# Attention weight preparation on GpSimd: the splits of P6 with P2 and of P7 with P4 are done in pairs, and the task lists are reordered to match

A Trainium2 kernel in raw Bass, reviewed for correctness before it was run.

## The reference

~~~python
import numpy as np
import jax
import jax.numpy as jnp
def _softmax(x, axis=-1):
    return jax.nn.softmax(x, axis=axis)
def _gelu(x):
    return jax.nn.gelu(x, approximate=True)
def _silu(x):
    return jax.nn.silu(x)
def _sigmoid(x):
    return jax.nn.sigmoid(x)
def _layernorm(x, axis=-1, eps=1e-05):
    m = jnp.mean(x, axis=axis, keepdims=True)
    v = jnp.var(x, axis=axis, keepdims=True)
    return (x - m) / jnp.sqrt(v + eps)
def _scatter_add(tgt, idx, src, axis=0):
    return tgt.at[idx].add(src)
def _segment_sum(src, seg, n):
    return jax.ops.segment_sum(src, seg, n)
kernel_name = 'mk_prb_d2_jaxref_r8_a6a3e3'
def setup_inputs(seed: int=0):
    np.random.seed(seed)
    _w = jnp.asarray
    def _L0_attn_setup():
        import jax, jax.numpy as jnp
        import numpy as np
        N_STATE = 64
        SEQ_L = 512
        BATCH, HCH = (16, 64)
        DT_MIN, DT_MAX = (0.001, 0.1)
        def _make_DPLR_HiPPO(N):
            P = np.sqrt(1 + 2 * np.arange(N))
            A = P[:, None] * P[None, :]
            A = np.tril(A) - np.diag(np.arange(N))
            nhippo = -A
            p = 0.5 * np.sqrt(2 * np.arange(1, N + 1) + 1.0)
            q = 2 * p
            S = nhippo + p[:, None] * q[None, :]
            Lambda, V = np.linalg.eig(S)
            Vc = V.conj().T
            p_t = Vc @ p
            q_t = Vc @ q.conj()
            return (Lambda, p_t, q_t, Vc)
        def _ri(z):
            return np.stack([z.real, z.imag], axis=-1).astype(np.float32)
        def _cplx(x_ri):
            return x_ri[..., 0] + 1j * x_ri[..., 1]
        def _s4_kernel(Lambda, p, q, B, Ct, step, L):
            Omega = jnp.exp(-2j * jnp.pi * (jnp.arange(L) / L))
            g = 2.0 / step * ((1.0 - Omega) / (1.0 + Omega))
            c = 2.0 / (1.0 + Omega)
            denom = g[:, None] - Lambda[None, :]
            cauchy = lambda v: (v[None, :] / denom).sum(-1)
            k00 = cauchy(Ct.conj() * B)
            k01 = cauchy(Ct.conj() * p)
            k10 = cauchy(q.conj() * B)
            k11 = cauchy(q.conj() * p)
            at_roots = c * (k00 - k01 * (1.0 / (1.0 + k11)) * k10)
            return jnp.fft.ifft(at_roots, L).real
        key = jax.random.key(seed)
        k_u, k_ct, k_b, k_d, k_ls = jax.random.split(key, 5)
        Lambda, p, q, Vc = _make_DPLR_HiPPO(N_STATE)
        u = jax.random.normal(k_u, (BATCH, HCH, SEQ_L), dtype=jnp.float32)
        Ct_ri = jax.random.normal(k_ct, (1, N_STATE, 2), dtype=jnp.float32) / np.sqrt(N_STATE)
        Bp = jax.random.normal(k_b, (N_STATE, 1), dtype=jnp.float32) / np.sqrt(N_STATE)
        D = jax.random.uniform(k_d, (1,), dtype=jnp.float32)
        log_step = jax.random.uniform(k_ls, (1,), dtype=jnp.float32, minval=np.log(DT_MIN), maxval=np.log(DT_MAX))
        return {'u': u, 'Lambda_ri': jnp.asarray(_ri(Lambda)), 'p_ri': jnp.asarray(_ri(p)), 'q_ri': jnp.asarray(_ri(q)), 'Vc_ri': jnp.asarray(_ri(Vc)), 'Ct_ri': Ct_ri, 'Bp': Bp, 'D': D, 'log_step': log_step}
    _L0_attn_in = _L0_attn_setup()
    def _L0_ffn_setup():
        import jax, jax.numpy as jnp
        import numpy as np
        D_MODEL = 512
        D_FF = 1376
        key = jax.random.key(seed)
        k1, k2, k3, k4 = jax.random.split(key, 4)
        x = jax.random.normal(k1, (2, 256, D_MODEL), dtype=jnp.float32)
        W_gate = jax.random.normal(k2, (D_FF, D_MODEL), dtype=jnp.float32) * D_MODEL ** (-0.5)
        W_up = jax.random.normal(k3, (D_FF, D_MODEL), dtype=jnp.float32) * D_MODEL ** (-0.5)
        W_down = jax.random.normal(k4, (D_MODEL, D_FF), dtype=jnp.float32) * D_FF ** (-0.5)
        return {'x': x, 'W_gate': W_gate, 'W_up': W_up, 'W_down': W_down}
    _L0_ffn_in = _L0_ffn_setup()
    def _L1_attn_setup():
        import jax, jax.numpy as jnp
        import numpy as np
        H = 32
        DN = 128
        DR = 64
        DV = 128
        DQ = DN + DR
        HID = 512
        NEG_INF = -1e+30
        key = jax.random.key(seed)
        k0, k1, k2, k3 = jax.random.split(key, 4)
        B, S = (4, 128)
        hidden_states = jax.random.normal(k0, (B, S, HID), dtype=jnp.float32)
        wq = jax.random.normal(k1, (HID, H * DQ), dtype=jnp.float32) * 0.02
        wkv = jax.random.normal(k2, (HID, H * (DN + DV) + DR), dtype=jnp.float32) * 0.02
        wo = jax.random.normal(k3, (H * DV, HID), dtype=jnp.float32) * 0.02
        return {'hidden_states': hidden_states, 'wq': wq, 'wkv': wkv, 'wo': wo}
    _L1_attn_in = _L1_attn_setup()
    def _L1_ffn_setup():
        import jax, jax.numpy as jnp
        import numpy as np
        B, S, D, O, E, R = (4, 256, 512, 512, 8, 16)
        SCALING = 32.0 / 16.0
        MAX_THRESHOLD = 0.125
        key = jax.random.key(seed)
        ks = jax.random.split(key, 8)
        return {'x': jax.random.normal(ks[0], (B, S, D), jnp.float32), 'W_base': jax.random.normal(ks[1], (O, D), jnp.float32) * (1.0 / np.sqrt(D)), 'b_base': jax.random.normal(ks[2], (O,), jnp.float32) * 0.02, 'W_gate': jax.random.normal(ks[3], (E, D), jnp.float32) * (1.0 / np.sqrt(D)), 'W_thr': jax.random.normal(ks[4], (D,), jnp.float32) * (1.0 / np.sqrt(D)), 'b_thr': jax.random.normal(ks[5], (1,), jnp.float32) * 0.02, 'A_w': jax.random.normal(ks[6], (E, R, D), jnp.float32) * (1.0 / np.sqrt(D)), 'B_w': jax.random.normal(ks[7], (E, O, R), jnp.float32) * (1.0 / np.sqrt(R))}
    _L1_ffn_in = _L1_ffn_setup()
    _d = {'L0_attn_u': _L0_attn_in['u'], 'L0_attn_Lambda_ri': _L0_attn_in['Lambda_ri'], 'L0_attn_p_ri': _L0_attn_in['p_ri'], 'L0_attn_q_ri': _L0_attn_in['q_ri'], 'L0_attn_Vc_ri': _L0_attn_in['Vc_ri'], 'L0_attn_Ct_ri': _L0_attn_in['Ct_ri'], 'L0_attn_Bp': _L0_attn_in['Bp'], 'L0_attn_D': _L0_attn_in['D'], 'L0_attn_log_step': _L0_attn_in['log_step'], 'L0_ffn_W_gate': _L0_ffn_in['W_gate'], 'L0_ffn_W_up': _L0_ffn_in['W_up'], 'L0_ffn_W_down': _L0_ffn_in['W_down'], 'L1_attn_wq': _L1_attn_in['wq'], 'L1_attn_wkv': _L1_attn_in['wkv'], 'L1_attn_wo': _L1_attn_in['wo'], 'L1_ffn_W_base': _L1_ffn_in['W_base'], 'L1_ffn_b_base': _L1_ffn_in['b_base'], 'L1_ffn_W_gate': _L1_ffn_in['W_gate'], 'L1_ffn_W_thr': _L1_ffn_in['W_thr'], 'L1_ffn_b_thr': _L1_ffn_in['b_thr'], 'L1_ffn_A_w': _L1_ffn_in['A_w'], 'L1_ffn_B_w': _L1_ffn_in['B_w']}
    _x0 = _d['L0_attn_u']
    _d['L0_attn_u'] = jax.random.normal(jax.random.fold_in(jax.random.key(seed), 1), (4, 256, 512), dtype=_x0.dtype)
    del _x0
    return _d
def reference(L0_attn_u, L0_attn_Lambda_ri, L0_attn_p_ri, L0_attn_q_ri, L0_attn_Vc_ri, L0_attn_Ct_ri, L0_attn_Bp, L0_attn_D, L0_attn_log_step, L0_ffn_W_gate, L0_ffn_W_up, L0_ffn_W_down, L1_attn_wq, L1_attn_wkv, L1_attn_wo, L1_ffn_W_base, L1_ffn_b_base, L1_ffn_W_gate, L1_ffn_W_thr, L1_ffn_b_thr, L1_ffn_A_w, L1_ffn_B_w):
    def _L0_attn_ref(u, Lambda_ri, p_ri, q_ri, Vc_ri, Ct_ri, Bp, D, log_step):
        import jax, jax.numpy as jnp
        import numpy as np
        N_STATE = 64
        SEQ_L = 512
        BATCH, HCH = (16, 64)
        DT_MIN, DT_MAX = (0.001, 0.1)
        def _make_DPLR_HiPPO(N):
            P = np.sqrt(1 + 2 * np.arange(N))
            A = P[:, None] * P[None, :]
            A = np.tril(A) - np.diag(np.arange(N))
            nhippo = -A
            p = 0.5 * np.sqrt(2 * np.arange(1, N + 1) + 1.0)
            q = 2 * p
            S = nhippo + p[:, None] * q[None, :]
            Lambda, V = np.linalg.eig(S)
            Vc = V.conj().T
            p_t = Vc @ p
            q_t = Vc @ q.conj()
            return (Lambda, p_t, q_t, Vc)
        def _ri(z):
            return np.stack([z.real, z.imag], axis=-1).astype(np.float32)
        def _cplx(x_ri):
            return x_ri[..., 0] + 1j * x_ri[..., 1]
        def _s4_kernel(Lambda, p, q, B, Ct, step, L):
            Omega = jnp.exp(-2j * jnp.pi * (jnp.arange(L) / L))
            g = 2.0 / step * ((1.0 - Omega) / (1.0 + Omega))
            c = 2.0 / (1.0 + Omega)
            denom = g[:, None] - Lambda[None, :]
            cauchy = lambda v: (v[None, :] / denom).sum(-1)
            k00 = cauchy(Ct.conj() * B)
            k01 = cauchy(Ct.conj() * p)
            k10 = cauchy(q.conj() * B)
            k11 = cauchy(q.conj() * p)
            at_roots = c * (k00 - k01 * (1.0 / (1.0 + k11)) * k10)
            return jnp.fft.ifft(at_roots, L).real
        L = u.shape[-1]
        Lambda = _cplx(Lambda_ri)
        p = _cplx(p_ri)
        q = _cplx(q_ri)
        Vc = _cplx(Vc_ri)
        Ct = _cplx(Ct_ri).reshape(-1)
        B = (Vc @ Bp.astype(Vc.dtype)).reshape(-1)
        step = jnp.exp(log_step)[0]
        K = _s4_kernel(Lambda, p, q, B, Ct, step, L).astype(u.dtype)
        n = 2 * L
        y = jnp.fft.irfft(jnp.fft.rfft(u, n=n) * jnp.fft.rfft(K, n=n), n=n)[..., :L]
        return y + D[0] * u
    def _L0_ffn_ref(x, W_gate, W_up, W_down):
        import jax, jax.numpy as jnp
        import numpy as np
        D_MODEL = 512
        D_FF = 1376
        out_shape = x.shape[:-1] + (W_down.shape[0],)
        xf = x.reshape(-1, x.shape[-1])
        up = jnp.einsum('td,fd->tf', xf, W_up)
        gate = jax.nn.silu(jnp.einsum('td,fd->tf', xf, W_gate))
        h = gate * up
        y = jnp.einsum('tf,df->td', h, W_down)
        return y.reshape(out_shape)
    def _L1_attn_ref(hidden_states, wq, wkv, wo):
        import jax, jax.numpy as jnp
        import numpy as np
        H = 32
        DN = 128
        DR = 64
        DV = 128
        DQ = DN + DR
        HID = 512
        NEG_INF = -1e+30
        B, S, D = hidden_states.shape
        q = jnp.einsum('bsd,de->bse', hidden_states, wq).reshape(B, S, H, DQ)
        kv = jnp.einsum('bsd,de->bse', hidden_states, wkv)
        k = kv[..., :H * DN].reshape(B, S, H, DN)
        v = kv[..., H * DN:H * (DN + DV)].reshape(B, S, H, DV)
        scale = DQ ** (-0.5)
        scores = jnp.einsum('bqhd,bkhd->bhqk', q[..., :DN], k) * scale
        causal = jnp.tril(jnp.ones((S, S), dtype=bool))
        scores = jnp.where(causal[None, None], scores, NEG_INF)
        probs = jax.nn.softmax(scores, axis=-1)
        attn = jnp.einsum('bhqk,bkhd->bqhd', probs, v).reshape(B, S, H * DV)
        return jnp.einsum('bse,ed->bsd', attn, wo)
    def _L1_ffn_ref(x, W_base, b_base, W_gate, W_thr, b_thr, A_w, B_w):
        import jax, jax.numpy as jnp
        import numpy as np
        B, S, D, O, E, R = (4, 256, 512, 512, 8, 16)
        SCALING = 32.0 / 16.0
        MAX_THRESHOLD = 0.125
        base = jnp.einsum('bsd,od->bso', x, W_base) + b_base
        xf = x.reshape(-1, D)
        gate = jax.nn.softmax(xf @ W_gate.T, axis=-1)
        thr = jax.nn.sigmoid(xf @ W_thr + b_thr[0]) * MAX_THRESHOLD
        adapted = gate - thr[:, None]
        selected = (adapted >= 0).astype(x.dtype)
        w = adapted * selected
        wsum = jnp.sum(w, axis=-1, keepdims=True)
        wsum = jnp.where(wsum == 0, jnp.ones_like(wsum), wsum)
        w = w / wsum
        h = jnp.einsum('nd,erd->ner', xf, A_w)
        moe = jnp.einsum('ner,ne,eor->no', h, w, B_w) * SCALING
        return base + moe.reshape(base.shape)
    x = L0_attn_u
    xn = _layernorm(x, axis=-1)
    x = x + _L0_attn_ref(xn, L0_attn_Lambda_ri, L0_attn_p_ri, L0_attn_q_ri, L0_attn_Vc_ri, L0_attn_Ct_ri, L0_attn_Bp, L0_attn_D, L0_attn_log_step) + _L0_ffn_ref(xn, L0_ffn_W_gate, L0_ffn_W_up, L0_ffn_W_down)
    xn = _layernorm(x, axis=-1)
    x = x + _L1_attn_ref(xn, L1_attn_wq, L1_attn_wkv, L1_attn_wo) + _L1_ffn_ref(xn, L1_ffn_W_base, L1_ffn_b_base, L1_ffn_W_gate, L1_ffn_W_thr, L1_ffn_b_thr, L1_ffn_A_w, L1_ffn_B_w)
    return x
_drawn_inputs = setup_inputs
def setup_inputs(seed=0):
    import zlib
    import numpy as np
    out = dict(_drawn_inputs(seed))
    spreads = {}
    factors = {'L0_attn_Lambda_ri': 8.0,
     'L0_attn_p_ri': 8.0,
     'L0_attn_q_ri': 8.0,
     'L0_attn_Vc_ri': 8.0,
     'L0_attn_Ct_ri': 8.0,
     'L0_attn_Bp': 8.0,
     'L1_attn_wq': 8.0,
     'L1_ffn_b_base': 6.463}
    for name, (base, spread) in spreads.items():
        noise = np.random.default_rng([zlib.crc32(name.encode()), seed]).standard_normal(out[name].shape)
        drawn = base * np.exp(spread * noise) if base else spread * noise
        out[name] = jnp.asarray(drawn.astype(out[name].dtype))
    for name, factor in factors.items():
        out[name] = (out[name] * factor).astype(out[name].dtype)
    return out
~~~

## The kernel before

This version passed the check below.

Parts that the change does not touch are left out, as marked.

~~~python
from contextlib import ExitStack
import concourse.bass as bass
from concourse import mybir
P = 128
F32 = mybir.dt.float32
F32R = mybir.dt.float32r
ALU = mybir.AluOpType
ACT = mybir.ActivationFunctionType
AX_X = mybir.AxisListType.X
BATCH, SEQ, DM = 4, 256, 512
TOK = BATCH * SEQ
NT = TOK // P
KD = DM // P
HALF = TOK // 2
TH = NT // 2
FF = 1376
NF = (FF + P - 1) // P
NS = 64
ND = 3
PAIR_TILES = 2 * ND
FT = KD // 2
HEADS, DH = 32, 128
QK_SCALE = float(192) ** -0.5
GH = 4
NG = HEADS // GH
PAIRS = GH * BATCH
PAIRED = 2
K_UNIT = 8.0
NE, RANK = 8, 16
ER = NE * RANK
WC = DM + ER + NE + 2
CUT = 384
LINE = 512
EPS = 1e-5
NEG = -1e30
MAX_THRESHOLD, SCALING = 0.125, 2.0
P1, P6, P2, P7, P4, P5, P3 = range(7)
NP = 7
EVACUATED = P2, P4, P5, P3
U2, C11, C11_LO, U3, C21, C21_LO, U4, C22, C22_LO, C12, C12_LO = range(1, 12)
NM = 11
LAST_VALUES = P1, P6, P2, P3
LAST_MIXES = {U2: 1, C11: 2, C11_LO: 3, C12: 4, C12_LO: 5}
AHEAD_V = range(BATCH)
HALF_D = DM // 2
BY_DIGIT = {"1": P1, "2": P2, "3": P3, "4": P4, "5": P5, "6": P6, "7": P7}
# ... lines 47 to 55 left out
FIRST = listed("""
    S0 X0 L0.5 R0 D0 D1 Z0
    S1 P0.3 L0.3 X1 P1.1 R1 K2 P1.6 P1.2 Q0.1 L1.2
    S2 H0 T1 X2 P1.7 O0 U1 R2 P1.4 O1
    S3 T2 L1.4 U2 X3 E1 R3 P1.5 D2 D3 Q0.6 Q0.2
    S4 L1.5 O2 T3 U3 X4 R4 M0.2 Q0.7 P1.3 O3
    S5 E3 T4 U4 X5 P2.1 R5 L1.3 K3 P2.6 D4 O4
    S6 T5 U5 X6 R6 Q0.4 P2.2 Z6 M0.4 D5 K4 O5
# ... lines 64 to 73 left out
MIDDLE = listed("""
    S0 X0 D0 D1 H-2 R0 L0.5 P0.3 P1.1 Z0
    S1 X1 W0.0 L0.3 O-2 H-1 K2 P1.6 R1 P1.2 Z1 W0.1
    S2 O-1 W0.2 L1.2 E-1 W0.3 H0 X2 R2 Z2 P1.7 P1.4
    S3 W0.4 X3 O0 L1.4 H1 Q0.1 R3 D2 P1.5 Z3 W0.5
    S4 K3 O1 E1 W0.6 H2 X4 R4 L1.5 Z4 P1.3 P2.1 W0.7 L1.3
    S5 D3 X5 R5 Q0.6 O2 Z5
    S6 H3 Q0.2 M0.2 Q0.7 O3 H4 E3 D4 X6 R6 Q0.4 P2.6 Z6 P2.2 O4
    S7 M0.4 L2.2 P2.7 H5 X7 R7 P2.4 L2.4 Z7 O5 E5 K4 H6 P2.5
    S8 L2.5 X8 R8 P2.3 Z8 P3.1 O6 W1.0
    S9 X9 D5 L2.3 Q0.5 H7 P3.6 W1.1 R9 M0.5 Q0.3 Q1.1 Z9
    S10 O7 H8 M0.3 Q1.6 X10 R10 Z10 Q1.2 M1.2
    S11 E7 Q1.7 K5 W1.2 X11 R11 P3.2 Q1.4 M1.4 Z11 L3.2 W1.3 P3.7 O8 H9 P3.4 Q1.5 L3.4 O9 M1.5 W1.4
    S12 E9 H10 X12 R12 P3.5 Z12
    S13 L3.5 X13 Q1.3 W1.5 R13 D6 O10 W1.6 H11 M1.3 P3.3 P4.1 Z13 L3.3 W1.7 O11 E11
    S14 H12 P4.6 X14 R14 D7 P4.2 O12 Z14
    S15 L4.2 P4.7 H13 X15 R15 P4.4 Z15 L4.4 O13 E13 P4.5
""")
LAST = listed("""
    S0 L0.5 H-2 X0 R0 P0.3 D0 D1 W0.0 Z0 P1.1 L0.3 P1.6
    S1 O-2 H-1 W0.1 X1 R1 Z1
    S2 O-1 K2 E-1 P1.2 W0.2 W0.3 H0 L1.2 P1.7 X2 R2 Z2 P1.4
    S3 D2 O0 W0.4 H1 L1.4 K3 X3 R3 W0.5 W0.6 Z3
    S4 P1.5 L1.5 O1 H2 X4 Q0.1 R4 Z4 E1 P1.3 P2.1 D3
    S5 W0.7 O2 H3 L1.3 X5 R5 Q0.6 Q0.2 Z5
    S6 X6 M0.2 Q0.3 O3 H4 E3 R6 M0.3 P2.6 P2.2 Z6
    S7 O4 H5 L2.2 X7 R7 P2.7 P2.4 Q1.1 Z7 L2.4 O5 Q1.6 D4 E5 D5
    S8 H6 X8 R8 P2.5 Z8 Q1.2
    S9 O6 L2.5 H7 X9 P2.3 M1.2 R9 P3.1 L2.3 Z9 Q1.3 P3.6
    S10 M1.3 O7 E7 H8 P3.2 L3.2 P3.7 X10 R10 P3.4
    S11 O8 H9 L3.4 T10 X11 R11 P3.5 O9 E9 U10 W1.0 W1.1 W1.2
    S12 T11 O10 U11 X12 R12 L3.5 P3.3 O11
    S13 T12 U12 E11 L3.3 X13 R13 W1.3 W1.4
    S14 O12 T13 U13 X14 W1.5 R14 O13 E13
    S15 W1.6 T14 U14 X15 W1.7 R15 W2.0 W2.1 T15 O14 U15 W2.2 O15 E15 W2.3 W2.4 W2.5 W2.6
""")
LAST = LAST + [
    ("W", 2, NT - 1, slice(0, HALF_D)), ("W", 2, NT - 1, slice(HALF_D, DM))]
def adds(steps):
    return [s for s in steps if s[0] == "W"]
def is_long(step):
    return step[0] == "P" and step[2] in EVACUATED or step[0] == "Q" and step[2] in (P4, P5, P3)
def ahead_users(long):
    if long:
        return [("P", 0, i) for i in (P2, P4, P5)]
    return [("V", 0, b) for b in AHEAD_V] + [("P", 0, i) for i in (P1, P6, P7)]
HEAD_BEGIN, HEAD_END = ["scale", "S1", P1, "S3", "S2", P6], [P2, "S4", P7, P4, P5, P3]
def forms(h, *parts):
    return [("form", h, part) for part in parts]
def value_forms(c, *parts):
    return [("wv", c, part) for part in parts]
WO = [("wo", r, h) for r in range(2) for h in range(PAIRED)]
NEXT_HEADS = forms(4, "scale", "S1", P1, "S3", "S2", P6)
SPLITS = (
    value_forms(1, "V1", "V24") + forms(1, P4, P5) + value_forms(1, "VS1", "VS3", "VS2", "V67") + forms(1, P3)
    + value_forms(1, "VS4", "V35") + forms(2, *HEAD_BEGIN) + forms(2, P2, "S4", P7, P4) + WO[0:2] + forms(2, P5, P3)
    + forms(3, *HEAD_BEGIN) + forms(3, P2) + value_forms(0, "V1") + forms(3, "S4", P7, P4, P5, P3)
    + value_forms(0, "V24", "VS1", "VS3", "VS2") + forms(4, *HEAD_BEGIN) + value_forms(0, "V67")
    + forms(4, P2, "S4", P7, P4) + value_forms(0, "VS4", "V35") + forms(4, P5, P3)
    + forms(5, *HEAD_BEGIN[:-1]) + WO[2:4] + forms(5, P6, P2, "S4", P7))
LAST_SPLITS = [task for task in SPLITS if task[0] == "form" and task[1] < GH or task[0] == "wv" and task[1] == 1
               or task[0] == "wo"]
AHEAD_SPLITS = (
    value_forms(0, "V1", "V24", "VS1", "VS3", "VS2") + [("v", 0, None), ("v", 1, None)] + forms(1, *HEAD_BEGIN)
    + [("v", 2, None), ("v", 3, None)] + value_forms(0, "V67", "VS4", "V35") + forms(1, P2, "S4", P7))
PIECES = [("wv", 1, 0), ("wv", 1, 1)] + WO[0:2] + [("wv", 0, 0), ("wv", 0, 1)] + WO[2:4]
LAST_PIECES = PIECES[0:2] + WO
AHEAD_PIECES = 4
RING = 2
WARM_UP = 24, 5
TOEP_AFTER = 6
BLOCKS = 4
def matmul3(nc, out, w_hi, w_lo, x_hi, x_lo, first, last):
    nc.tensor.matmul(out, w_hi, x_hi, start=first, stop=False)
    nc.tensor.matmul(out, w_hi, x_lo, start=False, stop=False)
    return nc.tensor.matmul(out, w_lo, x_hi, start=False, stop=last)
def as_f32(ap):
    return ap.bitcast(F32)
def layer0(nc, sem, shared, ins, ffn_sb, token_sb, expert_sb, small_sb, mix_sb):
    acc, xT_hi, xT_lo, ident, ident_dram, banks, y_done = shared
    (x, w_gu, w_down, lam, p_ri, q_ri, ct, vc, bp, d_skip, log_step, om_rows, om_cols, tables,
     w_comb, b_base, b_thr, w_expb) = ins
    G, D = 0, 4
    (hT_hi, hT_lo, hF, gu_stage, form_hi, form_lo, s1, work, sums, wd_hi, wd_lo, wd_stage, toep_hi, toep_lo, tab,
     gu_hi, gu_lo, mixed_f, silu_d) = ffn_sb
    tF_hi, tF_lo, xT_last = token_sb
    wc_hi, wc_lo, wb_hi, wb_lo, s4, *hwT = expert_sb
    vcs, bps, omc, cs, A, sm, ex, exi, bb, vv, dsk, st, mv, ln, gt = small_sb
    mixed, tT_hi, tT_lo, b1, mixed_ready = mix_sb
    xh = hF
    cos_t = tab[:, 0:FT * DM].rearrange("p (t l) -> p t l", t=FT)
    sin_t = tab[:, FT * DM:2 * FT * DM].rearrange("p (t l) -> p t l", t=FT)
    wc_stage = tab[:, 0:KD * WC].rearrange("p (k n) -> p k n", k=KD)
    wb_stage = tab[:, KD * WC:KD * WC + DM]
    bias = s4[:, 7, :]
    om = s4[0:NS, 2:5, :]
    xh_f = s4[:, 2:6, :]
    b1_f = s4[:, 6:8, :].rearrange("p a (t n) -> p (a t) n", n=2 * P)
    u2, u3 = sums[:, 0], sums[:, 1]
    silu_1, silu_2, p1 = (work[:, i] for i in range(3))
    uv = s4[:, 0, :].rearrange("p (a t j) -> p a t j", a=2, t=FT)
    hg = s4[:, 0:3, :].rearrange("p a b -> p (a b)")[:, 0:NT * (WC - DM)].rearrange("p (t n) -> p t n", t=NT)
    hw = s4[:, 3:5, :].rearrange("p a (t n) -> p (a t) n", n=ER)
    ge = s4[:, 5, 0:NT * NE].rearrange("p (t e) -> p t e", t=NT)
    gw = s4[:, 6, 0:NT * NE].rearrange("p (t e) -> p t e", t=NT)
    x_loaded = [sem(f"x_loaded{t}") for t in range(NT)]
    ident_loaded = sem("ident_loaded")
    gu_loaded = [sem(f"gu_loaded{i}") for i in range(2)]
    wd_loaded = [sem(f"wd_loaded{i}") for i in range(2)]
    s4_loaded = sem("s4_loaded")
# ... lines 184 to 258 left out
    F_ORDER = P1, P2, P6, P7, P4, P5, P3
    F_SHORT = P1, P2, P6, P7
    F_PLACE = {P1: 0, P2: 1, P6: 2, P3: 3, P7: 4, P4: 5, P5: 6}
    BY_RAW, BY_S2, BY_S3, BY_S1, BY_S4 = 1, 2, 3, 4, 5
    F_C11, F_U2, F_U3, F_C21, F_U4, F_C22, F_C12 = range(1, 8)
    SHORT_BANKS = D, D + 1, D + 2
# ... lines 265 to 330 left out
    def gpsimd_program(pool, ahead):
        def split_gate():
            pool.wait_ge(xn_done, TH)
            pool.wait_ge(gate_hi_done, 1)
            nc.gpsimd.tensor_tensor(gu_lo[:, 0, 0], gu_stage[:, 0, 0], as_f32(gu_hi[:, 0, 0]),
                                    ALU.subtract).then_inc(gate_ready, 1)
        def split_gu(f, m):
            n = 2 * f + m
            pool.wait_ge(gu_loaded[f % 2], 16 * (f // 2 + 1))
            pool.sem_inc(wait_passed, 1)
            nc.gpsimd.tensor_scalar(gu_hi[:, f, m], gu_stage[:, f % 2, m], 1.0, 1.0,
                                    ALU.mult, ALU.mult).then_inc(gu_hi_done, 1)
            pool.wait_ge(gu_hi_done, n)
            nc.gpsimd.tensor_tensor(gu_lo[:, f, m], gu_stage[:, f % 2, m], as_f32(gu_hi[:, f, m]),
                                    ALU.subtract).then_inc(gu_ready, 1)
        def blocks(f):
            stage = gu_stage[:, f % 2]
            return stage[:, 0, 0:2], stage[:, 0, 2:4], stage[:, 1, 0:2], stage[:, 1, 2:4]
        def add(out, left, right, op):
            return nc.gpsimd.tensor_tensor(out, left, right, op).then_inc(f_added, 1)
        def form_lo_part(f, part, src, first, end):
            pool.wait_ge(f_hi_done, f_form(f, part))
            nc.gpsimd.tensor_tensor(form_lo[:, first:end], src, as_f32(form_hi[:, first:end]),
                                    ALU.subtract).then_inc(f_ready, 1)
        def halves(f, m):
            return gu_stage[:, f % 2, m].rearrange("p (i c) n -> p i c n", i=2)
        def forms_begin(f):
            a11, a12, a21, a22 = blocks(f)
            pool.wait_ge(gu_loaded[f % 2], 16 * (f // 2 + 1))
            if f > ND:
                pool.wait_ge(f_ready, f_form(f - 1, BY_S1))
            add(s1[:, :], a21, a22, ALU.add)
            form_lo_part(f, BY_RAW, halves(f, 0), 0, 2)
            pool.wait_ge(f_added, f_add(f, 1))
            add(a21, a11, a21, ALU.subtract)
            pool.wait_ge(f_ready, f_form(f, BY_RAW))
            pool.wait_ge(f_added, f_add(f, 2))
            add(a11, s1[:, :], a11, ALU.subtract)
            pool.wait_ge(f_added, f_add(f, 3))
            add(a12, a12, a11, ALU.subtract)
            form_lo_part(f, BY_S2, a11.unsqueeze(1), 2, 3)
        def forms_middle(f):
            form_lo_part(f, BY_S3, halves(f, 1), 4, 6)
            form_lo_part(f, BY_S1, s1[:, :].unsqueeze(1), 6, 7)
        def forms_end(f):
            pool.wait_ge(f_added, f_add(f, 4))
            form_lo_part(f, BY_S4, blocks(f)[1].unsqueeze(1), 3, 4)
        def mixed_lo(t):
            cols = slice(t * P, (t + 1) * P)
            pool.wait_ge(f_mixed_hi, t + 1)
            nc.gpsimd.tensor_tensor(tF_lo[:, :, cols], mixed_f[:, t % 2], as_f32(tF_hi[:, :, cols]),
                                    ALU.subtract).then_inc(f_mixed_ready, 1)
        def split_wd(n):
            i = n % 2
            pool.wait_ge(wd_loaded[i], 16 * (n // 2 + 1))
            if n >= 2:
                pool.wait_ge(wd_used, n - 1)
            pool.sem_inc(wait_passed, 1)
            nc.gpsimd.tensor_scalar(wd_hi[:, i], wd_stage[:, i], 1.0, 1.0, ALU.mult, ALU.mult).then_inc(wd_hi_done, 1)
            pool.wait_ge(wd_hi_done, n + 1)
            nc.gpsimd.tensor_tensor(wd_lo[:, i], wd_stage[:, i], as_f32(wd_hi[:, i]),
                                    ALU.subtract).then_inc(wd_ready, 1)
        def split_comb(k):
            nc.gpsimd.tensor_scalar(wc_hi[:, k], wc_stage[:, k], 1.0, 1.0, ALU.mult, ALU.mult).then_inc(comb_hi_done, 1)
            pool.wait_ge(comb_hi_done, k + 1)
            nc.gpsimd.tensor_tensor(wc_lo[:, k], wc_stage[:, k], as_f32(wc_hi[:, k]),
# ... lines 397 to 427 left out
        split_comb(KD - 1)
        nc.gpsimd.tensor_scalar(wb_hi[:, :], wb_stage, 1.0, 1.0, ALU.mult, ALU.mult).then_inc(comb_hi_done, 1)
        pool.wait_ge(comb_hi_done, KD + 1)
        nc.gpsimd.tensor_tensor(wb_lo[:, :], wb_stage, as_f32(wb_hi[:, :]), ALU.subtract).then_inc(comb_ready, 1)
        pool.wait_ge(bias_loaded, 32)
        for t in range(NT):
# ... lines 434 to 436 left out
            pool.wait_ge(xn_done, NT + t + 1)
            nc.gpsimd.tensor_tensor(acc[:, t, :], acc[:, t, :], bias, ALU.add).then_inc(bias_added, 1)
        for t in range(TH):
            if t == 2:
# ... lines 441 to 445 left out
    def scalar_program(act, ahead):
# ... lines 447 to 480 left out
        def form_hi_part(f, part):
# ... lines 482 to 489 left out
            else:
                act.wait_ge(f_added, f_add(f, {BY_S1: 1, BY_S3: 2, BY_S2: 3, BY_S4: 4}[part]))
            nc.scalar.activation(form_hi[:, first:end], src, ACT.Copy).then_inc(f_hi_done, 1)
        def copy_p1(f):
            act.wait_ge(f_prod, f_product(f, P1))
# ... lines 495 to 534 left out
        def gate_exps():
            act.wait_ge(ge_in, 2)
            nc.scalar.activation(ge, ge, ACT.Exp).then_inc(ge_done, 1)
            nc.scalar.activation(gt[:, 1, :], gt[:, 0, :], ACT.Exp, scale=-1.0).then_inc(ge_done, 1)
        def hwT_evac(half):
            act.wait_ge(hwT_done, half + 1)
# ... lines 541 to 610 left out
    def vector_program(dve, ahead):
# ... lines 612 to 616 left out
        nc.vector.memset(gt[:, 8, :], 1.0).then_inc(ones_set, 1)
        nc.vector.memset(as_f32(wd_lo[:, 0, 0:P]), 0.0).then_inc(zeros_set, 1)
        def stats(t):
            return nc.vector.bn_stats(st[:, t % TH, :], acc[:, t, :])
        def variance(tiles):
# ... lines 622 to 624 left out
            js = slice(tiles[0] % TH, tiles[-1] % TH + 1)
            nc.vector.tensor_scalar(ln[:, 0, js], mv[:, js, 1], EPS, None, ALU.add).then_inc(var_done, 1)
        def inverse_deviation(n, tiles):
            dve.wait_ge(sd_done, n + 1)
# ... lines 629 to 647 left out
        def xT_evac(n, bank):
            dve.wait_ge(xT_hi_done, n + 1)
            cols = slice((n % NT) * P, (n % NT + 1) * P)
            nc.vector.tensor_tensor(xT_lo[:, :, cols], banks[:, bank, :].rearrange("p (k n) -> p k n", k=KD),
                                    as_f32(xT_hi[:, :, cols]), ALU.subtract).then_inc(xT_lo_done, 1)
        def h_first(f, silu, silued, bank):
            dve.wait_ge(silu_done, silued)
            nc.vector.tensor_tensor(banks[:, bank], banks[:, bank], silu, ALU.mult).then_inc(h_done, 1)
        def h_lo(f, bank):
            dve.wait_ge(h_hi_done, f + 1)
            nc.vector.tensor_tensor(hT_lo[:, f], banks[:, bank], as_f32(hT_hi[:, f]), ALU.subtract).then_inc(h_lo_done, 1)
        def h_second(f, silu, silued, bank):
            dve.wait_ge(silu_done, silued)
# ... lines 661 to 688 left out
        def f_tile(f):
# ... lines 690 to 692 left out
            nc.vector.tensor_tensor(bank[P2], p1, bank[P2], ALU.add).then_inc(f_mix, 1)
            dve.wait_ge(f_prod, f_product(f, P6))
            nc.vector.tensor_tensor(u2, p1, bank[P6], ALU.add).then_inc(f_mix, 1)
            dve.wait_ge(f_prod, f_product(f, P7))
            dve.wait_ge(f_mix, f_mixes(f, F_U2))
            nc.vector.tensor_tensor(u3, u2, bank[P7], ALU.add).then_inc(f_mix, 1)
            dve.wait_ge(f_prod, f_product(f, P4))
            dve.wait_ge(f_mix, f_mixes(f, F_U3))
# ... lines 701 to 712 left out
        def second_lo(chunks):
            for c in chunks:
                dve.wait_ge(h_hi_done, NF + c + 1)
                nc.vector.tensor_tensor(hT_lo[:, c], hF[:, c], as_f32(hT_hi[:, c]), ALU.subtract).then_inc(h_lo_done, 1)
        def keep(t):
            nc.vector.tensor_tensor(xh[:, t, 0:2 * P], xh[:, t, 2 * P:], banks[:, G + t, 2 * P:],
# ... lines 719 to 860 left out
        def gates():
# ... lines 862 to 866 left out
            nc.vector.tensor_tensor(ge, logits, wide(2), ALU.subtract).then_inc(ge_in, 1)
            nc.vector.tensor_scalar(gt[:, 0, :], hg[:, :, ER + NE], dsk[:, 1:2], None, ALU.add).then_inc(ge_in, 1)
            dve.wait_ge(ge_done, 2)
            nc.vector.tensor_reduce(gt[:, 3, :], ge, AX_X, ALU.add)
# ... lines 871 to 889 left out
        def hwT_evac(half):
            dve.wait_ge(hwT_hi_done, half + 1)
            nc.vector.tensor_tensor(hwT[2 * half + 1][:, :], banks[:, D, :].rearrange("p (t n) -> p t n", t=TH),
                                    as_f32(hwT[2 * half][:, :]), ALU.subtract).then_inc(hwT_lo_done, 1)
        def experts_add(tiles):
            for n in tiles:
# ... lines 896 to 1171 left out
def attention(nc, sem, shared, ins, late_sb, lasting_sb, pair_sb, mixed_ready, free):
    acc, xT_hi, xT_lo, ident, _, banks, y_done = shared
    w_qk, w_v, w_o, mask_dram, bounce, out = ins
    v_hi, v_lo, v_full, oT_hi, oT_lo, wo_hi, wo_lo, v_rest = late_sb
    (tT_hi, tT_lo, qT_hi, qT_lo, kT_hi, kT_lo, q_full, k_full, u2, u3, wqk_stage, form_hi, form_lo, s1, vf_hi, vf_lo,
     wvo_stage, mask) = lasting_sb
    prob, probT, pT, pT_hi, pT_lo, top, total, inv, u3v = pair_sb
    HALF_G = GH * DH // 2
    h_lo_done, comb_ready, xT_done, moe_added = free
    LONG, SHORT, S, O = (0, 1), (3, 6, 2), 4, 7
# ... lines 1182 to 1184 left out
    credit_given = sem("credit_given")
    prep_done = sem("prep_done")
    form_ready = sem("form_ready")
    vo_hi_done = sem("vo_hi_done")
    vo_ready = sem("vo_ready")
    prod_done = sem("prod_done")
    p1_copied = sem("p1_copied")
    mix_done = sem("mix_done")
# ... lines 1193 to 1231 left out
    def head(g, h):
        return g * GH + h
    def products(g, h, i):
        return g * (GH * NP) + h * NP + i + 1 + PROD0
    def mixes(g, h, m):
# ... lines 1237 to 1255 left out
    def value_form(i):
        if i in (P5, P3):
            return [w[:, int(i == P5), HALF:].rearrange("p (c n) -> p c n", c=FT) for w in (xT_hi, xT_lo)]
        at = (P1, P6, P7, P2, P4).index(i)
        return vf_hi[:, at], vf_lo[:, at]
    def value_place(j, i):
# ... lines 1262 to 1321 left out
    def sync_program(sp):
        def load_qk(g, h):
            if h >= RING:
                sp.wait_ge(form_ready, g * (GH * NP) + (h - 1) * NP)
            sp.dma_start(wqk_stage[:, h % RING], w_qk[head(g, h)]).then_inc(qk_loaded[h % RING], 16)
        def load_vo(g, i, src):
            sp.wait_ge(vo_ready, pieces(g, i) - RING)
            sp.dma_start(wvo_stage[:, i % RING], src).then_inc(vo_loaded[i % RING], 16)
        def source(g, i, task):
            kind, n, h = task
# ... lines 1332 to 1353 left out
                elif kind == "K":
                    load_qk(g, n)
                elif kind == "Z":
                    bounce_pair(g, steps, n)
        sp.wait_ge(credit_given, 1)
        sp.wait_ge(h_lo_done, 2 * NF)
        for h in range(RING):
            sp.dma_start(wqk_stage[:, h], w_qk[h]).then_inc(qk_loaded[h], 16)
        sp.wait_ge(comb_ready, KD + 1)
        sp.wait_ge(xT_done, 2 * NT)
        sp.dma_start(mask[:, :], mask_dram).then_inc(mask_loaded, 16)
        for k in range(AHEAD_PIECES):
            if k >= RING:
                sp.wait_ge(vo_ready, k - RING + 1)
            sp.dma_start(wvo_stage[:, k % RING],
                         w_v[NG, k] if k < 2 else w_v[0, k - 2]).then_inc(vo_loaded[k % RING], 16)
        groups(sp, group)
        ends = [step for step in LAST if step[0:2] == ("W", 2)]
        for step in ends:
            t, part = step[2], w_cols(step)
            sp.wait_ge(w_added, w_count(NG - 1, LAST, step))
            sp.dma_start(out[t * P:(t + 1) * P, part], acc[:, t, part]).then_inc(out_done, 16)
        sp.wait_ge(out_done, 16 * len(ends))
    def prepare(pool, g, h, part):
        stage = wqk_stage[:, h % RING]
        a11, a12, a21, a22 = stage[:, 0, 0:2], stage[:, 0, 2:4], stage[:, 1, 0:2], stage[:, 1, 2:4]
        order = HEAD_BEGIN + HEAD_END
        done = g * (GH * len(order)) + h * len(order)
        def after(what):
            pool.wait_ge(prep_done, done + order.index(what) + 1)
        if part == "scale":
            pool.wait_ge(qk_loaded[h % RING], g * (16 * GH // RING) + 16 * (h // RING + 1))
            pool.sem_inc(wait_passed, 1)
            nc.gpsimd.tensor_scalar(stage[:, 1], stage[:, 1], K_UNIT, 1.0, ALU.mult, ALU.mult).then_inc(prep_done, 1)
        elif part == "S1":
            after("scale")
            nc.gpsimd.tensor_tensor(s1[:, :], a21, a22, ALU.add).then_inc(prep_done, 1)
        elif part == "S3":
            nc.gpsimd.tensor_tensor(a21, a11, a21, ALU.subtract).then_inc(prep_done, 1)
        elif part == "S2":
            after("S1")
            nc.gpsimd.tensor_tensor(a11, s1[:, :], a11, ALU.subtract).then_inc(prep_done, 1)
        elif part == "S4":
            after("S2")
            nc.gpsimd.tensor_tensor(a12, a12, a11, ALU.subtract).then_inc(prep_done, 1)
        else:
            src, made = {P1: (a11, None), P6: (a11, "S2"), P2: (a12, None), P7: (a21, "S3"),
                         P4: (a22, "scale"), P5: (s1, "S1"), P3: (a12, "S4")}[part]
            if made:
                after(made)
            pool.wait_ge(prod_done, products(g, h - 1, part))
            pool.sem_inc(wait_passed, 1)
            nc.gpsimd.tensor_scalar(form_hi[:, part], src[:, :], 1.0, 1.0, ALU.mult, ALU.mult).then_inc(prep_done, 1)
            after(part)
            nc.gpsimd.tensor_tensor(form_lo[:, part], src[:, :], as_f32(form_hi[:, part]),
                                    ALU.subtract).then_inc(form_ready, 1)
    def split_piece(pool, i, hi, lo, count):
        nc.gpsimd.tensor_scalar(hi, wvo_stage[:, i % RING], 1.0, 1.0, ALU.mult, ALU.mult).then_inc(vo_hi_done, 1)
        pool.wait_ge(vo_hi_done, count)
        nc.gpsimd.tensor_tensor(lo, wvo_stage[:, i % RING], as_f32(hi), ALU.subtract).then_inc(vo_ready, 1)
    def prepare_values(pool, turn, c, part, loaded, released, used):
        a11, a21 = wvo_stage[:, 0, 0:HALF_G], wvo_stage[:, 0, HALF_G:]
        a12, a22 = wvo_stage[:, 1, 0:HALF_G], wvo_stage[:, 1, HALF_G:]
        order = ["V1", "V24", "VS1", "VS3", "VS2", "V67", "V35"]
        done, ready = turn * len(order), turn * 4
        def after(what):
            pool.wait_ge(vprep_done, done + order.index(what) + 1)
        def add(out, left, right, op):
            return nc.gpsimd.tensor_tensor(out, left, right, op)
        if part == "VS1":
            pool.wait_ge(vform_ready, ready + 2)
            pool.sem_inc(wait_passed, 1)
            add(a22, a21, a22, ALU.add).then_inc(vprep_done, 1)
        elif part == "VS3":
            after("VS1")
            add(a21, a11, a21, ALU.subtract).then_inc(vprep_done, 1)
        elif part == "VS2":
            after("VS3")
            add(a11, a22, a11, ALU.subtract).then_inc(vprep_done, 1)
        elif part == "VS4":
            pool.wait_ge(vform_ready, ready + 3)
            add(a12, a12, a11, ALU.subtract).then_inc(vo_ready, 1)
        else:
            if part == "V1":
                for i in range(RING):
                    pool.wait_ge(vo_loaded[i], loaded)
                src, at, last = a11, (vf_hi[:, 0, c], vf_lo[:, 0, c]), P1
            elif part == "V24":
                src, at, last = two(wvo_stage[:, 1]), (vf_hi[:, 3:5, c], vf_lo[:, 3:5, c]), P4
            elif part == "V67":
                after("VS2")
                src, at, last = two(wvo_stage[:, 0]), (vf_hi[:, 1:3, c], vf_lo[:, 1:3, c]), P7
            else:
                pool.wait_ge(vo_ready, released)
                cols = slice(HALF + c * HALF_G, HALF + (c + 1) * HALF_G)
                src, at, last = two(wvo_stage[:, 1]), (xT_hi[:, 0:2, cols], xT_lo[:, 0:2, cols]), P3
            if used is not None:
                pool.wait_ge(vprod_done, used + last)
            elif last in (P7, P3):
                pool.wait_ge(v_done, BATCH)
            pool.sem_inc(wait_passed, 1)
            nc.gpsimd.tensor_scalar(at[0], src, 1.0, 1.0, ALU.mult, ALU.mult).then_inc(vprep_done, 1)
            after(part)
            add(at[1], src, as_f32(at[0]), ALU.subtract).then_inc(vform_ready, 1)
            if part == "V35":
                pool.wait_ge(vform_ready, ready + 4)
                pool.sem_inc(vo_ready, 1)
    def gpsimd_ahead(pool, part):
        if part == 0:
            for what in HEAD_BEGIN + HEAD_END:
                prepare(pool, 0, 0, what)
            return
        for k in range(RING):
            pool.wait_ge(vo_loaded[k], 16)
            hi, lo = (w[:, 2 * k:2 * k + 2].rearrange("p c n -> p (c n)") for w in first_wv)
            split_piece(pool, k, hi, lo, k + 1)
    def gpsimd_program(pool):
        for kind, n, what in AHEAD_SPLITS:
            if kind == "form":
                prepare(pool, 0, n, what)
            elif kind == "wv":
                prepare_values(pool, 0, n, what, 32, 3, None)
            else:
                pool.wait_ge(v_copied, n + 1)
                nc.gpsimd.tensor_tensor(v_lo[:, n, 0:HALF_G], v_rest[:, 0, n, 0:HALF_G],
                                        as_f32(v_hi[:, n, 0:HALF_G]), ALU.subtract).then_inc(v_split, 1)
        def group(g, steps):
            order = LAST_PIECES if steps is LAST else PIECES
            loads = 16 * len(PIECES) // RING
            for kind, n, what in LAST_SPLITS if steps is LAST else SPLITS:
# ... lines 1484 to 1486 left out
                if kind == "wv":
                    i = order.index((kind, n, 0))
                    used = g * (2 * NP) + (NP if n == 0 else -NP) + 1
                    prepare_values(pool, 2 * g + (1 if n else 2), n, what,
                                   g * loads + 16 * (i // RING + 1 + AHEAD_PIECES // RING), pieces(g, i),
                                   None if n and steps is FIRST else used)
                    continue
                i = order.index((kind, n, what))
                pool.wait_ge(vo_loaded[i % RING], g * loads + 16 * (i // RING + 1 + AHEAD_PIECES // RING))
                if n and steps is LAST:
                    pool.wait_ge(prod_done, products(g, GH - 1, P3))
                    hi, lo = late_wo[0][:, what], late_wo[1][:, what]
                else:
                    if n or steps is not FIRST:
                        pool.wait_ge(w_done, w_count(g, steps, ("W", n, NT - 1)))
                    hi, lo = wo_hi[:, what], wo_lo[:, what]
                pool.sem_inc(wait_passed, 1)
                split_piece(pool, i, hi, lo, g * len(WO) + WO.index((kind, n, what)) + 1 + RING)
        groups(pool, group)
    def copy_p1(act, g, h, bank):
        act.wait_ge(prod_done, products(g, h, P1))
        act.wait_ge(mix_done, mixes(g, h - 1, C22))
        nc.scalar.activation(u3[:, :], bank, ACT.Copy).then_inc(p1_copied, 1)
    def qk_evac_hi(act, g, steps, h, i):
        (src, hi, _), (src_full, full) = evacuated(g, h, i)
        act.wait_ge(mix_done, mixes(g, h, {P2: C11, P4: C21, P5: C22, P3: C12}[i]))
        if h or steps is not FIRST:
            act.wait_ge(s_done, g * PAIRS + h * BATCH - (2 if i in (P2, P4) else 0))
        nc.scalar.activation(full, src_full, ACT.Copy)
        nc.scalar.activation(hi, src, ACT.Copy).then_inc(qk_hi_done, 1)
    def qk_evac_lo(dve, g, steps, h, i):
        (src, hi, lo), _ = evacuated(g, h, i)
        dve.wait_ge(qk_hi_done, g * (4 * GH) + 4 * h + EVACUATED.index(i) + 1)
        nc.vector.tensor_tensor(lo, src, as_f32(hi), ALU.subtract).then_inc(mix_done, 1)
    def combine(dve, g, steps, h, i):
        bank = turn_bank(g, ("P", h, i))
        dve.wait_ge(prod_done, products(g, h, i))
        if i == P6:
            dve.wait_ge(p1_copied, g * GH + h + 1)
            nc.vector.tensor_tensor(u2[:, :], u3[:, :], bank, ALU.add).then_inc(mix_done, 1)
        elif i == P2:
            nc.vector.tensor_tensor(bank, u3[:, :], bank, ALU.add).then_inc(mix_done, 1)
        elif i == P7:
            dve.wait_ge(mix_done, mixes(g, h, U2))
            nc.vector.tensor_tensor(u3[:, :], u2[:, :], bank, ALU.add).then_inc(mix_done, 1)
# ... lines 1532 to 1540 left out
    def product(pe, g, h, i, bank):
        right, k0, half = {P1: ((xT_hi, xT_lo), 0, 0), P6: ((tT_hi, tT_lo), FT, 0), P2: ((xT_hi, xT_lo), FT, 0),
                           P7: ((tT_hi, tT_lo), 2 * FT, 0), P4: ((tT_hi, tT_lo), 0, 0),
                           P5: ((tT_hi, tT_lo), 3 * FT, 0), P3: ((xT_hi, xT_lo), FT, 1)}[i]
        cols = slice(half * HALF, (half + 1) * HALF)
        pe.wait_ge(form_ready, g * (GH * NP) + h * NP + i + 1)
        for c in range(FT):
            ins = matmul3(nc, bank, form_hi[:, i, c], form_lo[:, i, c],
                          right[0][:, k0 + c, cols], right[1][:, k0 + c, cols], c == 0, c == FT - 1)
        ins.then_inc(prod_done, 1)
    def wait_turn(pe, g, step):
        long = is_long(step)
# ... lines 1553 to 1556 left out
        steps = FIRST if at == 0 else LAST if at == NG - 1 else MIDDLE
        freed = {P6: U2, P2: C11_LO, P7: U3, P4: C21_LO, P5: C22_LO, P3: C12_LO}
        if kind == "W":
            pe.wait_ge(w_added, w_count(at, steps, ("W", *what)))
# ... lines 1561 to 1585 left out
    def value_product(pe, g, steps, j, i):
        step = ("Q", j, i)
        left, k0, half = {P1: ((xT_hi, xT_lo), 0, 0), P6: ((tT_hi, tT_lo), FT, 0), P2: ((xT_hi, xT_lo), FT, 0),
                          P7: ((tT_hi, tT_lo), 2 * FT, 0), P4: ((tT_hi, tT_lo), 0, 0),
                          P5: ((tT_hi, tT_lo), 3 * FT, 0), P3: ((xT_hi, xT_lo), FT, 1)}[i]
        right = value_form(i)
        pe.wait_ge(vform_ready, g * 8 + 4 + {P1: 1, P2: 2, P4: 2, P6: 3, P7: 3, P3: 4, P5: 4}[i])
        wait_turn(pe, g, step)
        bank = two(turn_bank(g, step))
# ... lines 1595 to 1619 left out
    def value_evac_lo(dve, g, steps, j, i):
        b, cols = value_place(j, i)
        dve.wait_ge(vhi_done, value_evacs(g, steps, j, i))
        nc.vector.tensor_tensor(v_lo[:, b, cols], two(turn_bank(g, ("Q", j, i)))[:, 0], as_f32(v_hi[:, b, cols]),
                                ALU.subtract).then_inc(vmix_done, 1)
    def combine_values(dve, g, steps, j, i):
        bank, p1, u2 = two(turn_bank(g, ("Q", j, i))), two(u3v[:, :]), u2v(j)
        dve.wait_ge(vprod_done, value_products(g, steps, j, i))
        if i == P6:
            dve.wait_ge(vp1_copied, g * 2 + j + 1)
            if steps is not FIRST:
                dve.wait_ge(o_done, g * PAIRS - BATCH + j + 3)
            nc.vector.tensor_tensor(u2, p1, bank, ALU.add).then_inc(vmix_done, 1)
        elif i == P2:
            nc.vector.tensor_tensor(bank, p1, bank, ALU.add).then_inc(vmix_done, 1)
        elif i == P7:
            dve.wait_ge(vmix_done, value_mixes(g, steps, j, U2))
            nc.vector.tensor_tensor(p1, u2, bank, ALU.add).then_inc(vmix_done, 1)
# ... lines 1638 to 1724 left out
    def vector_program(dve):
        def group(g, steps):
            for step in steps:
                kind, n = step[0], step[1]
                if kind == "S":
# ... lines 1730 to 1732 left out
                    elif n or steps is not FIRST:
                        dve.wait_ge(block_turned, bounces(g, n - 1) + 1)
                    dve.sem_inc(wait_passed, 1)
                    for r, pr, sc, ma in row_tiles(n):
                        ins = nc.vector.tensor_tensor_reduce(out=pr, in0=sc, in1=ma, scale=-QK_SCALE / K_UNIT,
# ... lines 1738 to 1762 left out
                elif kind == "U":
                    dve.wait_ge(pT_hi_done, g * PAIRS + n + 1)
                    nc.vector.tensor_tensor(pT_lo[:, :], banks[:, S + n % 2, 0:2 * P],
                                            as_f32(pT_hi[:, :]), ALU.subtract).then_inc(pT_ready, 1)
                elif kind == "H":
                    dve.wait_ge(pT_hi_done, g * PAIRS + n + 1)
                    nc.vector.tensor_tensor(by_block(pT_lo[:, :]), landed(n)[:, 0:2], by_block(as_f32(pT_hi[:, :])),
                                            ALU.subtract).then_inc(pT_ready, 1)
                elif kind == "E":
                    hi, lo = o_part(steps, n)
                    dve.wait_ge(oT_hi_done, g * (PAIRS // 2) + n // 2 + 1)
                    nc.vector.tensor_tensor(lo, banks[:, O], as_f32(hi), ALU.subtract).then_inc(oT_ready, 1)
        dve.wait_ge(mask_loaded, 16)
        groups(dve, group)
# ... lines 1777 to 1856 left out
def build(nc, x, w_gu, w_down, lam, p_ri, q_ri, ct, vc, bp, d_skip, log_step, om_rows, om_cols, tables,
          w_comb, b_base, b_thr, w_expb, w_qk, w_v, w_o, identity, mask, out):
    bounce = nc.dram_tensor("bounce", (2, P, 3 * P), F32, kind="Internal").ap()
    with ExitStack() as ctx:
        def place(stack, *tensors):
            return [stack.enter_context(nc.sbuf_tensor(name, shape, dt)) for name, shape, dt in tensors]
        def split(name, shape):
            return (f"{name}_hi", shape, F32R), (f"{name}_lo", shape, F32R)
        def sem(name):
            return ctx.enter_context(nc.semaphore(name))
# ... lines 1867 to 1901 left out
        CHUNK, STAGE = HALF, 2 * KD * P
# ... lines 1903 to 1924 left out
        banks = ctx.enter_context(nc.psum_tensor("banks", [P, 8, DM], F32))
# ... lines 1926 to 2008 left out
ORDER = ["x", "w_gu", "w_down", "lam", "p_ri", "q_ri", "ct", "vc", "bp", "d_skip", "log_step", "om_rows", "om_cols",
         "tables", "w_comb", "b_base", "b_thr", "w_expb", "w_qk", "w_v", "w_o", "identity", "mask"]
def kernel(**inputs):
# ... lines 2012 to 2017 left out
    for name in ORDER:
        arrays[f"in_{name}"] = np.ascontiguousarray(data[name])
        args.append(nc.dram_tensor(f"in_{name}", arrays[f"in_{name}"].shape, F32, kind="ExternalInput").ap())
    out = nc.dram_tensor("out", (TOK, DM), F32, kind="ExternalOutput").ap()
# ... lines 2022 to 2025 left out
~~~

## The change

The seven forms of each head's query/key weights are split into a rounded high part and a remainder on GpSimd. P6 and P2 come from the two halves of one staged row, and P7 and P4 from the two halves of the other. Their destination slots are adjacent, so one `tensor_scalar` and one `tensor_tensor` can serve two forms at once. This removes four GpSimd instructions and several waits per head, while the TensorEngine still sees seven `form_ready` counts per head.

~~~diff
--- before.py
+++ after.py
@@ -116,27 +116,28 @@
 def ahead_users(long):
     if long:
         return [("P", 0, i) for i in (P2, P4, P5)]
     return [("V", 0, b) for b in AHEAD_V] + [("P", 0, i) for i in (P1, P6, P7)]
-HEAD_BEGIN, HEAD_END = ["scale", "S1", P1, "S3", "S2", P6], [P2, "S4", P7, P4, P5, P3]
+P6_P2, P7_P4 = "P6_P2", "P7_P4"
+JOINT = {P6_P2: (P6, P2, 0, "S2"), P7_P4: (P7, P4, 1, "S3")}
+HEAD_BEGIN, HEAD_END = ["scale", "S1", P1, "S3", "S2", P6_P2], ["S4", P7_P4, P5, P3]
 def forms(h, *parts):
     return [("form", h, part) for part in parts]
 def value_forms(c, *parts):
     return [("wv", c, part) for part in parts]
 WO = [("wo", r, h) for r in range(2) for h in range(PAIRED)]
-NEXT_HEADS = forms(4, "scale", "S1", P1, "S3", "S2", P6)
 SPLITS = (
-    value_forms(1, "V1", "V24") + forms(1, P4, P5) + value_forms(1, "VS1", "VS3", "VS2", "V67") + forms(1, P3)
-    + value_forms(1, "VS4", "V35") + forms(2, *HEAD_BEGIN) + forms(2, P2, "S4", P7, P4) + WO[0:2] + forms(2, P5, P3)
-    + forms(3, *HEAD_BEGIN) + forms(3, P2) + value_forms(0, "V1") + forms(3, "S4", P7, P4, P5, P3)
+    value_forms(1, "V1", "V24") + forms(1, P5) + value_forms(1, "VS1", "VS3", "VS2", "V67") + forms(1, P3)
+    + value_forms(1, "VS4", "V35") + forms(2, *HEAD_BEGIN) + forms(2, "S4", P7_P4) + WO[0:2] + forms(2, P5, P3)
+    + forms(3, *HEAD_BEGIN) + value_forms(0, "V1") + forms(3, "S4", P7_P4, P5, P3)
     + value_forms(0, "V24", "VS1", "VS3", "VS2") + forms(4, *HEAD_BEGIN) + value_forms(0, "V67")
-    + forms(4, P2, "S4", P7, P4) + value_forms(0, "VS4", "V35") + forms(4, P5, P3)
-    + forms(5, *HEAD_BEGIN[:-1]) + WO[2:4] + forms(5, P6, P2, "S4", P7))
+    + forms(4, "S4", P7_P4) + value_forms(0, "VS4", "V35") + forms(4, P5, P3)
+    + forms(5, *HEAD_BEGIN[:-1]) + WO[2:4] + forms(5, P6_P2, "S4", P7_P4))
 LAST_SPLITS = [task for task in SPLITS if task[0] == "form" and task[1] < GH or task[0] == "wv" and task[1] == 1
                or task[0] == "wo"]
 AHEAD_SPLITS = (
     value_forms(0, "V1", "V24", "VS1", "VS3", "VS2") + [("v", 0, None), ("v", 1, None)] + forms(1, *HEAD_BEGIN)
-    + [("v", 2, None), ("v", 3, None)] + value_forms(0, "V67", "VS4", "V35") + forms(1, P2, "S4", P7))
+    + [("v", 2, None), ("v", 3, None)] + value_forms(0, "V67", "VS4", "V35") + forms(1, "S4", P7_P4))
 PIECES = [("wv", 1, 0), ("wv", 1, 1)] + WO[0:2] + [("wv", 0, 0), ("wv", 0, 1)] + WO[2:4]
 LAST_PIECES = PIECES[0:2] + WO
 AHEAD_PIECES = 4
 RING = 2
@@ -1395,11 +1396,20 @@
             nc.gpsimd.tensor_tensor(a11, s1[:, :], a11, ALU.subtract).then_inc(prep_done, 1)
         elif part == "S4":
             after("S2")
             nc.gpsimd.tensor_tensor(a12, a12, a11, ALU.subtract).then_inc(prep_done, 1)
+        elif part in JOINT:
+            one, other, row, made = JOINT[part]
+            after(made)
+            pool.wait_ge(prod_done, products(g, h - 1, other))
+            pool.sem_inc(wait_passed, 1)
+            both = stage[:, row].rearrange("p (i c) n -> p i c n", i=2)
+            hi, lo = form_hi[:, one:other + 1], form_lo[:, one:other + 1]
+            nc.gpsimd.tensor_scalar(hi, both, 1.0, 1.0, ALU.mult, ALU.mult).then_inc(prep_done, 1)
+            after(part)
+            nc.gpsimd.tensor_tensor(lo, both, as_f32(hi), ALU.subtract).then_inc(form_ready, 2)
         else:
-            src, made = {P1: (a11, None), P6: (a11, "S2"), P2: (a12, None), P7: (a21, "S3"),
-                         P4: (a22, "scale"), P5: (s1, "S1"), P3: (a12, "S4")}[part]
+            src, made = {P1: (a11, None), P5: (s1, "S1"), P3: (a12, "S4")}[part]
             if made:
                 after(made)
             pool.wait_ge(prod_done, products(g, h - 1, part))
             pool.sem_inc(wait_passed, 1)
~~~

## The check

The check is the build for the chip, then a run in the instruction-level simulator with its race detector on. The run must end, and the outputs must be finite and agree with the reference within bounds. The ways it can end:

A. it passes
B. a data race: two accesses to the same memory (SBUF, PSUM or DRAM) that nothing orders, a PSUM bank conflict among them
C. a semaphore race: a wait that different increments can meet, or an increment or clear that is not ordered with a wait and can change what the wait sees
D. deadlock or hang: instructions wait on each other for ever, whether the build finds the cycle, the simulator stops, or the run times out
E. NaN or inf turns up in an output or on the way
F. wrong values: finite, but they differ from the reference by more than the check allows
G. a read of memory that was never written or still holds another tile's data, or an access out of bounds
H. the build refuses the kernel: no space, an operand or instruction that the hardware rules do not allow, or a check of the builder such as low-precision accumulation
I. the chip stops the program with an error

## The review, before the run

**Layout.** The order is `P1, P6, P2, P7, P4, P5, P3 = range(7)`, so P6 and P2 are slots 1 and 2, and P7 and P4 are slots 3 and 4. `form_hi[:, one:other + 1]` therefore covers exactly the intended pair. `stage[:, row].rearrange("p (i c) n -> p i c n", i=2)` gives a11, a12 for row 0 and a21, a22 for row 1. These match the old sources in the same order. Source and destination are both [P, 2, 2, n] and contiguous. Layer 0 already uses the same rearrangement in `halves`.

**Values read.**
- P6 needs a11 after S2, and P2 needs a12 before S4. The joint task waits with `after("S2")`, and S4 comes after it in every list.
- P7 needs a21 after S3, and P4 needs the scaled a22. `after("S3")` is count 4 of the head, which includes "scale" at count 1.
- S4 overwrites a12 after the joint remainder has read it. This is the same GpSimd program order that the old P2 and S4 relied on.

**`prep_done`.** Each head now has ten entries and ten increments, because a joint task adds one. `done` uses `len(order)`, so it follows. Execution order must equal list order:
- Head 1 runs HEAD_BEGIN, S4 and P7_P4 ahead, then P5 and P3 in the group.
- Heads 2, 3 and 4 run in order.
- Head 5 runs HEAD_BEGIN without its last entry, then P6_P2, S4, P7_P4. The next group supplies P5 and P3 as head 1.

No entry is missing or doubled. The `task[1] < GH` filter keeps heads 1 to 3 intact for the last group.

**`form_ready`.** The increments are 1 + 2 + 2 + 1 + 1 = 7. `product` waits for `i + 1`, so P6 and P2 (2 and 3) pass at 3, and P7 and P4 (4 and 5) pass at 5. `load_qk` waits for multiples of 7, reached only after P3's remainder, the last reader of the stage.

**Slots used again.** The joint task waits for `products(g, h - 1, other)`, the later of the two old products. TensorE completes in order, so both slots are free. For head 0 of group 0, the values lie between two that the old code already waited for.

**Deadlock.** Three waits move earlier past value tasks in GpSimd's order.
- Ahead, P2 of head 1 now precedes the last two "v" tasks and V67. It needs head 0's P2 product, whose form comes from `gpsimd_ahead`. No ahead product shown needs those later tasks.
- Head 1's P4 form moves before V1 and V24 of piece 1. In group 0 it waits for head 0's P4, listed in `ahead_users`. Later it waits for P4.4 in S15 of the previous group, while Q0.1, which needs V1, comes in the next group's list.
- P2 of head 4 now precedes V67 of piece 0 and waits for P3.2. V24 of piece 0 already waited for Q1.4, which stands after P3.2 in S11 of `MIDDLE`, and V67 serves the next group.

For `MIDDLE`, P2.6 needs P1.2 (S1), P3.6 needs P2.2 (S6) and P1.7 needs the earlier P4.4. All point backwards. The rest of `FIRST` is not shown, but its visible part has the same order.

**Races.** The high write is ordered after the old products by `prod_done`, the remainder after the high part by `after(part)`, and the matmul after the remainder by `form_ready`. Only GpSimd increments `form_ready` and `prep_done` in the shown code.

**Numerics.** Every element goes through the same multiply by one and the same subtraction.

**Least trusted place.** `.then_inc(form_ready, 2)` is the only compute increment above one in view. The Trainium skill's overview speaks of compute semaphores incrementing by 1. The call takes a count, though, and a jump from 1 to 3 satisfies every greater-or-equal wait. A smaller doubt is the removed `NEXT_HEADS`: no shown line uses it, and `SPLITS` spells head 4 out itself.

Chances: A 0.89, B 0.02, C 0.015, D 0.03, E 0.003, F 0.01, G 0.005, H 0.025, I 0.002.

Forecast: A

## The result

The version failed with a data race.

~~~text
RaceCondition: Single-core race (core 0)
WRITE(wqk_stage) without proper synchronization with prior op READ(wqk_stage) which is Pool instruction #159, but this WRITE is only synchronized with Pool instructions through #158.
Prior Instruction I-1791 :  PL TensorTensor out=[dt.float32r@form_lo_set+256:[[1792, 128], [1, 512]]] in=[dt.float32@wqk_stage_set:[[2048, 128], [1, 512]], dt.float32@form_hi_set+256:[[1792, 128], [1, 512]]] op=AluOpType.subtract  update:S[form_ready]+=2
Current Instruction I-1793 :  PL TensorTensor wait:S[prep_done]>=5 out=[dt.float32@wqk_stage_set+256:[[2048, 128], [1, 256]]] in=[dt.float32@wqk_stage_set+256:[[2048, 128], [1, 256]], dt.float32@wqk_stage_set:[[2048, 128], [1, 256]]] op=AluOpType.subtract  update:S[prep_done]++1
~~~

## The repair

A later version passed the same check. Against the failing version:

~~~diff
--- before.py
+++ after.py
@@ -1389,19 +1389,19 @@
         elif part == "S1":
             after("scale")
             nc.gpsimd.tensor_tensor(s1[:, :], a21, a22, ALU.add).then_inc(prep_done, 1)
         elif part == "S3":
             nc.gpsimd.tensor_tensor(a21, a11, a21, ALU.subtract).then_inc(prep_done, 1)
         elif part == "S2":
             after("S1")
             nc.gpsimd.tensor_tensor(a11, s1[:, :], a11, ALU.subtract).then_inc(prep_done, 1)
         elif part == "S4":
-            after("S2")
+            pool.wait_ge(form_ready, g * (GH * NP) + h * NP + 3)
             nc.gpsimd.tensor_tensor(a12, a12, a11, ALU.subtract).then_inc(prep_done, 1)
         elif part in JOINT:
             one, other, row, made = JOINT[part]
             after(made)
             pool.wait_ge(prod_done, products(g, h - 1, other))
             pool.sem_inc(wait_passed, 1)
             both = stage[:, row].rearrange("p (i c) n -> p i c n", i=2)
             hi, lo = form_hi[:, one:other + 1], form_lo[:, one:other + 1]
             nc.gpsimd.tensor_scalar(hi, both, 1.0, 1.0, ALU.mult, ALU.mult).then_inc(prep_done, 1)
~~~

## Why

**The fault.** S4 overwrites a12 in the stage. The instruction just before it on GpSimd, the joint remainder of P6 and P2, reads a12. No semaphore wait covers that read.

**Which trip.** The message shows S4 waiting for `S[prep_done]>=5`. S2 is the fifth entry of `order`, so `after("S2")` gives `done + 5`. A value of 5 means `done` is 0, which is head 0 of group 0, prepared in `gpsimd_ahead`.

**The two accesses.**
- The reader is `nc.gpsimd.tensor_tensor(lo, both, as_f32(hi), ALU.subtract).then_inc(form_ready, 2)`. It reads `wqk_stage_set:[[2048, 128], [1, 512]]`, which is a11 and a12. It is Pool instruction #159.
- The writer is `nc.gpsimd.tensor_tensor(a12, a12, a11, ALU.subtract)`. It writes `wqk_stage_set+256:[[2048, 128], [1, 256]]`, which is a12.

**Why the tool says #158.** The reader itself waits with `after(part)`, which is `prep_done` at least 6. Only the joint high part brings the count to 6. GpSimd has therefore seen the high part complete, and that fits #158. S4's own wait for 5 is weaker and adds nothing. The reader reports on `form_ready`, and S4 does not wait on `form_ready`.

**Why the earlier version passed.** It lacked the same wait. P2's remainder read a12, reported on `form_ready`, and S4 followed with `after("S2")`. What changed is the shape of the read:
- Before, P2's remainder read exactly the 256 elements that S4 overwrote, in the same order.
- Now element 256 + j is at position 256 + j of the reader but at position j of S4. The overwrite begins at the middle of the read.

The failing version gives a second comparison. S3 reads a11 and S2 overwrites a11 directly after, with only `after("S1")`. That pair comes earlier in head 0, has equal patterns, and was not the pair reported. Together these suggest that the detector accepts a same-engine overwrite without a wait when the overwriting instruction works in place, as S4 does on a12 and S2 on a11, and the two patterns agree. No line of the message states that rule, so it is an inference.

**The repair.** One line changes: `after("S2")` becomes `pool.wait_ge(form_ready, g * (GH * NP) + h * NP + 3)`. Within a head, `form_ready` rises by 1 for P1 and by 2 for the joint P6 and P2. The count reaches base + 3 only when the joint remainder has completed, so the read is ordered before the overwrite.

Dropping the wait for S2 loses nothing. The joint remainder could start only at `prep_done` 6, and S2 was the fifth. The wait cannot hang on its own account, because its producer stands earlier in the same queue.

This is a real ordering on the reader's completion, not a way round the check. The remaining lines of the repair's diff are context. The second joint task needs nothing similar: after P7 and P4, row 1 is next written by `load_qk`, which waits for all seven forms of the head that used the slot.

**Not settled.** The exact rule by which the detector accepted the old pair is not shown. A run with the joint split and a read in matching pieces would test it; that is not run.

## On a chip

Probably only the checker objects, though no chip run is shown. The Trainium skill's "GPSIMD Engine Reference" says that core k serves the same 16 partitions of every instruction and starts the next one when it has finished its share. Both instructions here cover the same 128 partitions, so each core would read its a12 before overwriting it.

## The review in hindsight

The step that went wrong is: "S4 overwrites a12 after the joint remainder has read it. This is the same GpSimd program order that the old P2 and S4 relied on." It took program order as enough and took the new pair to be equivalent to the old one. The read had grown from 256 elements to 512, so it no longer matched the overwrite element for element. The "Races" paragraph then listed only orders on the form buffers and left out overwrites of the stage.

Two places in the printed code pointed at the missing wait. In `forms_begin`, the remainder of `halves(f, 0)` reads both halves of a row, and `pool.wait_ge(f_ready, f_form(f, BY_RAW))` stands before a half is overwritten. In `prepare_values`, "VS1" waits with `pool.wait_ge(vform_ready, ready + 2)` for V24's two-part remainder before it writes a22. Both wait on the remainder's own semaphore. S4 waited only on `prep_done`, which the joint remainder never increments.

The review spent its doubt on `.then_inc(form_ready, 2)`, which was sound, and gave B 0.02.

## What to carry to other kernels

When two instructions are merged into one with a wider read, check again every later overwrite of any part of that read, even on the same engine. Ask which semaphore the wider reader increments, and whether the overwriting instruction waits on that one. A same-engine pair that passed the race detector without a wait may stop passing once its access patterns differ. Compare with places in the same kernel that already merge such reads, and check whether the new pair needs a wait like theirs.
